# A change to a kernel

A Trainium2 kernel in raw Bass. Each change is traced through the code before it is run; then its result is given, and at the end why.

## The inputs

From the reference program:

~~~python
kernel_name = 'mk_seq_postln_d2_jaxref_r8_2a2c57'
~~~

The reference program's inputs, by name, type and shape:

~~~text
L0_attn_hidden_size: float32 [4, 256, 512]
L0_attn_Wq_c: float32 [192, 512]
L0_attn_bq_c: float32 [192]
L0_attn_Wq_up: float32 [6144, 192]
L0_attn_bq_up: float32 [6144]
L0_attn_Wkv_c: float32 [128, 512]
L0_attn_bkv_c: float32 [128]
L0_attn_Wkv_up: float32 [8192, 64]
L0_attn_bkv_up: float32 [8192]
L0_attn_Wo: float32 [512, 128]
L0_attn_bo: float32 [512]
L0_ffn_gate_wq: int32 [1376, 512]
L0_ffn_up_wq: int32 [1376, 512]
L0_ffn_down_wq: int32 [512, 1376]
L0_ffn_gate_scale: float32 [1376]
L0_ffn_up_scale: float32 [1376]
L0_ffn_down_scale: float32 [512]
L1_attn_wq: float32 [512, 6144]
L1_attn_wkv: float32 [512, 8256]
L1_attn_wo: float32 [4096, 512]
L1_ffn_W: float32 [512, 512]
L1_ffn_b: float32 [512]
L1_ffn_Wq: float32 [256, 512]
L1_ffn_Wk: float32 [256, 512]
L1_ffn_A: float32 [8, 16, 512]
L1_ffn_Bm: float32 [8, 512, 16]
~~~

## The kernel

This version passes the check below. Parts that the changes do not touch are left out, as marked.

~~~python
from contextlib import ExitStack
import numpy as np
import concourse.bass as bass
from concourse import mybir
F32 = mybir.dt.float32
F32R = mybir.dt.float32r
I32 = mybir.dt.int32
ALU = mybir.AluOpType
ACT = mybir.ActivationFunctionType
AX = mybir.AxisListType.X
P = 128
NB, S, HID = 4, 256, 512
T = NB * S
NT = T // P
KC = HID // P
HALF = 512
EPS = 1e-5
NH = 32
# ... lines 19 to 23 left out
INTER = 1376
EXACT = 256
NI = -(-INTER // P)
# ... lines 27 to 29 left out
E, DK, R = 8, 32, 16
W1H = E * DK + E * R // 2
W1F = HID + 2 * W1H
# ... lines 33 to 53 left out
    def sb(self, name, shape, dt=F32):
        return self.ctx.enter_context(self.nc.sbuf_tensor(f"{self.tag}_{name}", shape, dt))
# ... lines 56 to 60 left out
    def sem(self, name):
        return self.ctx.enter_context(self.nc.semaphore(f"{self.tag}_{name}"))
def build(nc, io):
    with ExitStack() as ctx:
# ... lines 65 to 76 stand in the diff
            "tick": k.sem("tick"),
            "ln": {n: k.sem(n) for n in ("st", "mv", "add", "rs", "xn", "t", "hi", "lo")},
            "m": {"st": k.sb("st", [P, NT, 6]), "mv": k.sb("mv", [P, NT, 2]), "rs": k.sb("rs", [P, NT]),
                  "mh": k.sb("mh", [P, 4])},
# ... lines 81 to 98 left out
        with ExitStack() as later:
            kit("l", later).sb("homes", [P, attn1.words])
            with ExitStack() as m:
                end = FFN1(kit("e", m), io, g, raw, norm2)
            with ExitStack() as m:
                attn1.run(kit("c", m), norm1, norm2, ffn0, end)
def head_weights(k):
    return {"w": k.sb("w", [P, W0]), "wv": k.sb("wv", [P, VH]), "w_in": k.sem("w0_in"), "wv_in": k.sem("wv_in")}
def tail_weights(k):
    def each(name, shape, dt=F32):
# ... lines 109 to 117 stand in the diff
def attention0_prepare(nc, k, io, g, accs, first):
    res, ident = g["res"], g["ident"]
# ... lines 120 to 127 stand in the diff
        wraw = t.sb("wraw", [P, KC, 3 * P])
        whi = t.sb("whi", [P, KC, 3 * P], F32R)
        wlo = t.sb("wlo", [P, KC, 3 * P], F32R)
        kvraw = t.sb("kvraw", [P, T])
        bias = t.sb("bias", [P, 3])
        zero = t.sb("zero", [P, P])
        bv = t.sb("bv", [P, NH])
        bo = t.sb("bo", [P, HID])
# ... lines 136 to 146 left out
        with nc.Block() as block:
            @block.sync
            def _(sp):
                for n, c in pieces:
# ... lines 151 to 153 left out
                    tok = slice(n * HALF, (n + 1) * HALF)
# ... lines 155 to 159 left out
                sp.dma_start(bo[:, :], io["bo0"][None, :].to_broadcast([P, HID])).then_inc(s_res, 16)
                sp.dma_start(res[:, :, :], io["x"].rearrange("(t p) n -> p t n", p=P)).then_inc(s_res, 16)
                sp.dma_start(bv[:, :], io["bv0"]).then_inc(s_bv, 16)
                sp.dma_start(g["wo"][:, :], io["wo0"]).then_inc(s_bv, 16)
            @block.gpsimd
            def _(pool):
# ... lines 166 to 172 left out
                for j in range(NT):
                    pool.tensor_tensor(res[:, j, :], res[:, j, :], bo[:, :], ALU.add).then_inc(s_pre, 1)
            @block.scalar
            def _(act):
                def x_hi(n):
                    tok = slice(n * HALF, (n + 1) * HALF)
# ... lines 179 to 187 left out
                for i, (m, n) in enumerate(chunks):
                    tok = slice(n * HALF, (n + 1) * HALF)
# ... lines 190 to 199 left out
                for n in range(2):
                    act.wait_ge(s_tr, n + 1)
                    src = banks[2 + n][:, :].rearrange("p (t l) -> p t l", l=P)
                    act.activation(cs[:, 4 * n:4 * n + 4, 0:KVL], src[:, :, 0:KVL], ACT.Identity).then_inc(s_chi, 1)
            @block.vector
            def _(dve):
                for i, (n, c) in enumerate(pieces):
# ... lines 207 to 210 left out
                    tok = slice(n * HALF, (n + 1) * HALF)
# ... lines 212 to 215 left out
                for i, (m, n) in enumerate(chunks):
                    tok = slice(n * HALF, (n + 1) * HALF)
# ... lines 218 to 226 left out
                for n in range(2):
                    dve.wait_ge(s_chi, n + 1)
                    src = banks[2 + n][:, :].rearrange("p (t l) -> p t l", l=P)
                    dve.tensor_tensor(cs[:, 4 * n:4 * n + 4, KVL:P], src[:, :, 0:KVL],
                                      f32(cs[:, 4 * n:4 * n + 4, 0:KVL]), ALU.subtract).then_inc(s_clo, 1)
                dve.wait_ge(s_bv, 32)
                dve.tensor_reduce(g["bvs"][:, :], bv[:, :], AX, ALU.add).then_inc(s_clo, 1)
            @block.tensor
            def _(pe):
                for i, (m, n) in enumerate(chunks):
                    need(pe, s_lo, i - 1)
                    tok = slice(n * HALF, (n + 1) * HALF)
# ... lines 239 to 256 left out
    return dict(qa=qa, qb=qb, kv=kv, cs=cs)
def attention0_heads(nc, k, io, g, lat, acc, first, tail, norm, ffn, after, attn1):
    qa, qb, kv, cs = lat["qa"], lat["qb"], lat["kv"], lat["cs"]
    ident = g["ident"]
    NS, NPAIR = NB * NH, 2 * NH
    OUT0 = 2 * (2 * TAIL0 + TAIL - 1) + 8
# ... lines 263 to 283 stand in the diff
        bo = t.ps("bo")
        s_w, s_wv, s_tick = first["w_in"], first["wv_in"], g["tick"]
        s_gmm, s_graw, s_gpool, s_ghi, s_glo = (k.sem(x) for x in ("g_mm", "g_raw", "g_pool", "g_hi", "g_lo"))
        s_qmm, s_qhi, s_qlo = k.sem("q_mm"), k.sem("q_hi"), k.sem("q_lo")
# ... lines 288 to 290 left out
        s_wvh, s_wvl, s_om = k.sem("wv_hi"), k.sem("wv_mix"), k.sem("om")
        s_odup = [k.sem(f"o_dup{i}") for i in range(2)]
        s_os, s_mm, s_add, s_y, s_mag1, s_magT = (k.sem(x) for x in ("os", "mm", "add", "y", "mag1", "magT"))
        res, wo, os = g["res"], g["wo"], tail["os"]
        turned = [acc[0], bq]
        banks = [bs[0], bs[1], bt[0], bt[1]]
        sync, scalar, vector, gpsimd, tensor = ffn.programs(norm, after, attn1, bo, acc[1], banks, turned, s_y)
# ... lines 298 to 323 left out
        def merged_weights(h):
            i = tail_index(h)
            return (gms, gb) if i is None else (tail["gms"][i], tail["gb"][i])
# ... lines 327 to 337 left out
        with nc.Block() as block:
            @block.sync
            def _(sp):
# ... lines 341 to 344 left out
                def fetch_wv(h):
                    need(sp, s_wvl, 2 * h)
                    sp.dma_start(wv[:, :], io["wv_head0"][bass.ds(h, 1), :, :].rearrange("a p n -> (a p) n"))\
                      .then_inc(s_wv, 16)
                def fetch_part(h):
                    need(sp, s_mag, h)
                    sp.dma_start(part[:, :], parts[bass.ds(h, 1), :, :].rearrange("a p n -> (a p) n"))\
# ... lines 352 to 428 left out
            def _(act):
# ... lines 430 to 447 left out
                def outs(p, par):
                    act.wait_ge(s_pv, 2 * p + 2)
                    act.activation(o[par][0][:, :], bo[:, :], ACT.Identity).then_inc(s_ohi, 1)
# ... lines 451 to 492 left out
            def _(dve):
# ... lines 494 to 514 left out
                def inverse(s, b):
                    dve.wait_ge(s_exp, s + 1)
                    dve.reciprocal(rinv[b][:, :], rsum[b][:, :]).then_inc(s_inv, 1)
# ... lines 518 to 564 left out
                def largest():
                    magT = tail["magT"]
                    dve.wait_ge(s_magT, 1)
                    dve.tensor_reduce(magT[:, 0:1], bs[0][0:1, 0:P], AX, ALU.max).then_inc(s_mag1, 1)
                    dve.wait_ge(s_mag1, 2)
                    dve.tensor_scalar(g["largest"][:, :], magT[:, 0:1], 1e6, None, ALU.min).then_inc(s_mag1, 1)
# ... lines 571 to 585 left out
            def _(pe):
# ... lines 587 to 644 left out
                def out(j):
# ... lines 646 to 654 left out
                    pe.matmul((banks[j - 4] if c else turned[j % 2])[:, :], os[:, j * P:(j + 1) * P], wo[:, :],
# ... lines 656 to 703 left out
class Norm:
    def __init__(self, g, nth):
        self.res, self.xT, self.ident, self.m, self.s = g["res"], g["xT"], g["ident"], g["m"], g["ln"]
        self.tiles, self.halves = nth * NT, nth * 2
    def stats(self, dve, j, ready):
        dve.wait_ge(*ready)
        dve.bn_stats(self.m["st"][:, j, :], self.res[:, j, :]).then_inc(self.s["st"], 1)
    def spread(self, dve, q):
        dve.wait_ge(self.s["st"], self.tiles + 4 * q + 4)
        for j in range(4 * q, 4 * q + 4):
            dve.bn_aggr(self.m["mv"][:, j, :], self.m["st"][:, j, :]).then_inc(self.s["mv"], 1)
        dve.wait_ge(self.s["mv"], self.tiles + 4 * q + 4)
        var = self.m["mv"][:, 4 * q:4 * q + 4, 1]
        dve.tensor_scalar(var, var, EPS, None, ALU.add).then_inc(self.s["add"], 1)
    def power(self, pool, q):
        pool.wait_ge(self.s["add"], self.halves + q + 1)
        pool.tensor_tensor(self.m["rs"][:, 4 * q:4 * q + 4], self.m["mv"][:, 4 * q:4 * q + 4, 1],
                           self.m["mh"][:, :], ALU.pow).then_inc(self.s["rs"], 1)
    def scale(self, dve, j):
        dve.wait_ge(self.s["rs"], self.halves + j // 4 + 1)
        dve.tensor_scalar(self.res[:, j, :], self.res[:, j, :], self.m["mv"][:, j, 0:1], self.m["rs"][:, j:j + 1],
# ... lines 725 to 743 left out
    def split_until(self, j):
        return self.s["lo"], self.tiles + j + 1
class FFN0:
    def __init__(self, nc, k, io, g):
# ... lines 748 to 756 stand in the diff
        self.s_whi = [k.sem(f"w{i}_hi") for i in range(3)]
        self.s_wlo = [k.sem(f"w{i}_lo") for i in range(3)]
        self.s_mm = [k.sem(f"mm{i}") for i in range(3)]
        self.s_res = k.sem("res")
    def load(self, sp, n, i, pieces):
        for j in pieces:
            need(sp, self.s_wlo[j], n)
            sp.dma_start(self.wi[:, j, :], self.io["w_ffn0"][bass.ds(i, 1), :, j * HID:(j + 1) * HID]
                         .rearrange("a p n -> (a p) n")).then_inc(self.s_in[j], 16)
    def first_loads(self, sp):
        self.load(sp, 0, 0, (0, 1, 2))
        sp.dma_start(self.gs[:, :], self.io["gate_scale"]).then_inc(self.s_sc, 16)
        sp.dma_start(self.us[:, :], self.io["up_scale"]).then_inc(self.s_sc, 16)
        sp.dma_start(self.ds[:, :], self.io["down_scale"][None, :].to_broadcast([P, HID])).then_inc(self.s_sc, 16)
    def hi(self, act, j, n):
        act.wait_ge(self.s_in[j], 16 * n + 16)
        need(act, self.s_mm[j], n)
        act.activation(self.ws[0][:, j, :], self.wi[:, j, :], ACT.Identity).then_inc(self.s_whi[j], 1)
    def lo(self, dve, j, n):
        dve.wait_ge(self.s_whi[j], n + 1)
        dve.tensor_tensor(self.ws[1][:, j, :], self.wi[:, j, :], f32(self.ws[0][:, j, :]), ALU.subtract)\
# ... lines 778 to 784 left out
    def take(self, dve, c):
        dve.wait_ge(self.s_mm[2], (c + 1) * NI)
        need(dve, self.s_res, 4 * c)
        for j in range(4):
            dve.tensor_tensor(self.g["y"][:, j, :], self.bd[j][:, :], self.ds[:, :], ALU.mult).then_inc(self.s_y, 1)
    def programs(self, before, after, attn1, bg, bu, bd, turned, s_oy):
        k, g = self.k, self.g
        wi, ws, gs, us, ds = self.wi, self.ws, self.gs, self.us, self.ds
# ... lines 793 to 799 left out
        N = 2 * NI
        peeled = {0, 1, 2, 3, 4, *range(NI, NI + 6), N - 1}
        first_round = {2: (before, 1), NI + 3: (after, 0)}
        def norm_part(n, part):
            for start, (norm, q) in first_round.items():
                if isinstance(n, int) and n == start + part:
                    return norm, q
            return None, None
        def norm_turns(pe, n):
            for part in range(2):
                norm, q = norm_part(n, part)
                if norm:
                    for i in range(2):
                        norm.turn(pe, 4 * q + 2 * part + i, turned)
        def norm_splits(split, eng, n):
            for part in range(2):
                norm, q = norm_part(n, part + 1)
                if norm:
                    for i in range(2):
                        j = 4 * q + 2 * part + i
# ... lines 820 to 823 left out
        def rounds(eng, round_):
            for c in range(2):
                lo, hi = c * NI, (c + 1) * NI
# ... lines 827 to 835 left out
        def sync(sp):
            def loads(n, i):
                if isinstance(n, int) and n in (2, NI + 1):
                    sp.wait_ge(s_mm[0], 1)
                    attn1.load_qk(sp, int(n > 2))
                if isinstance(n, int) and n in (3, NI):
# ... lines 842 to 844 left out
                if not isinstance(n, int) or n > 1:
                    self.load(sp, n - 1, NI - 1 if isinstance(n, int) and n == NI else i - 1, (2,))
            rounds(sp, loads)
            self.load(sp, N - 1, NI - 1, (2,))
        def scalar(act):
# ... lines 850 to 854 left out
            def round_(n, i):
# ... lines 856 to 859 left out
                if has(n, N):
                    act.wait_ge(s_mm[0], n + 1)
                    act.activation(sg[:, :], bg[:, :], ACT.Silu, scale=gs[:, bass.ds(i, 1)]).then_inc(s_sg, 1)
# ... lines 863 to 867 left out
        def vector(dve):
            dve.wait_ge(s_sc, 48)
            def round_(n, i):
# ... lines 871 to 877 left out
                if isinstance(n, int) and n == NI + 2:
# ... lines 879 to 889 left out
                if has(n, N):
# ... lines 891 to 895 left out
                    dve.scalar_tensor_tensor(out=h[:, :], in0=bu[:, :], scalar=us[:, bass.ds(i, 1)], in1=sg[:, :],
# ... lines 897 to 912 left out
        def tensor(pe, first):
# ... lines 914 to 921 left out
            def wide(j, bank, n, tok):
                pe.wait_ge(s_wlo[j], n + 1)
                for kc in range(KC):
                    w = tuple(x[:, j, kc * P:(kc + 1) * P] for x in ws)
                    m = products(bank[:, :], w, (xhi[:, kc, tok], xlo[:, kc, tok]), False, kc == 0, kc == KC - 1)
                m.then_inc(s_mm[j], 1)
            def down(n):
                first = isinstance(n, int) and n % NI == 0
                pe.wait_ge(s_hlo, n + 1)
                pe.wait_ge(s_wlo[2], n + 1)
                for j in range(4):
                    hh = tuple(x[:, j * P:(j + 1) * P] for x in hs)
                    m = products(bd[j][:, :], (ws[0][:, 2, :], ws[1][:, 2, :]), hh, True, first, False)
                m.then_inc(s_mm[2], 1)
            half = [0]
            def round_(n, i):
                if isinstance(n, int):
                    half[0] = n // NI
                tok = slice(half[0] * HALF, (half[0] + 1) * HALF)
                if isinstance(n, int) and n in (0, NI):
                    pe.wait_ge(*before.split_until(NT - 1 if n else 3))
# ... lines 943 to 948 left out
                if isinstance(n, int) and n == NI + 1:
# ... lines 950 to 964 left out
class Attention1:
    A11, S2, A12, S3, S1, A22, S4, A21 = range(8)
    BLOCK = 2 * P
    PIECE = 2 * HID
    GROUPS = ((0, 1), (1, 3), (3, 5), (5, 7))
    def __init__(self, nc, k, io, g, ffn_raw):
        self.nc, self.k, self.io, self.g, self.ffn_raw = nc, k, io, g, ffn_raw
# ... lines 972 to 981 stand in the diff
        self.sw = tuple(k.sb(f"sw_{z}", [P, 7 * n], F32R) for z in ("hi", "lo"))
        wo_last = k.under("wo_last", [P, 2, self.PIECE], F32R)
        self.wo_last = (wo_last[:, 0, :], wo_last[:, 1, :])
# ... lines 985 to 991 left out
    def load_qk(self, sp, h):
        need(sp, self.s_wlo, 4 * h)
        w = self.io["w_qk1"][bass.ds(h, 1), :, :, :].rearrange("a p i n -> (a p) i n")
# ... lines 995 to 997 left out
    def load(self, sp, n, gr):
        need(sp, self.s_volo[n], gr)
        sp.dma_start(self.raw[n][:, :], self.io[f"w_{n}1"][bass.ds(gr, 1), :, :].rearrange("a p n -> (a p) n"))\
# ... lines 1001 to 1024 left out
    def split(self, pool, n, gr, used=()):
# ... lines 1026 to 1029 left out
        hi, lo = self.wo_last if n == "o" and isinstance(gr, int) and gr == NG - 1 else self.ws[n]
# ... lines 1031 to 1043 left out
    def first_blocks(self, pool, norm):
        pool.wait_ge(*norm.split_until(3))
        xhi, xlo = (f32(x[:, :, 0:HALF]) for x in self.g["xT"])
# ... lines 1047 to 1049 left out
    def run(self, k, before, after, ffn0, end):
# ... lines 1051 to 1056 left out
        NSTEP = NB * NH
        qk = [k.sb(f"qk{i}", [P, 2, 2, T], F32R) for i in range(2)]
        v = tuple(k.sb(f"v_{z}", [P, NT, 2 * DV], F32R) for z in ("hi", "lo"))
        traw = k.under("traw", [P, 4, 2, HALF])
# ... lines 1061 to 1071 stand in the diff
        bo = [k.ps(f"bo{i}") for i in range(2)]
        s_x, s_y, s_copy, s_sum, s_sumhi, s_sumlo, s_khi, s_klo = (
            k.sem(n) for n in ("x", "y", "copy", "sum", "sum_hi", "sum_lo", "k_hi", "k_lo"))
        s_vmm, s_vhi, s_vlo, s_omm, s_oadd = (k.sem(n) for n in ("vmm", "vhi", "vlo", "omm", "oadd"))
# ... lines 1076 to 1086 left out
                group(gr)
            group(NG - 1)
            epilogue()
        def in_last(gr):
# ... lines 1091 to 1100 stand in the diff
            if isinstance(s, int) and s >= 8 * (NG - 1):
                return o_last[hd][z][:, tok]
            return oT[z][:, hd, tok]
        turned = [bo[0], bo[1], bt, bs[1]]
        late = range(4, NT)
        with nc.Block() as block:
            @block.sync
            def _(sp):
# ... lines 1109 to 1127 left out
                end.sync(sp)
            @block.gpsimd
            def _(pool):
# ... lines 1131 to 1135 left out
                def unit(gr, hd):
                    h = 2 * gr + hd
                    to = qk[1 - hd]
                    first, second = slice(0, HALF), slice(HALF, T)
# ... lines 1140 to 1173 left out
                def epilogue():
# ... lines 1175 to 1178 left out
                    end.gpsimd(pool)
                sweep(pool, prologue, unit, epilogue)
            @block.scalar
            def _(act):
# ... lines 1183 to 1189 left out
                def normalise(s, t):
                    act.wait_ge(s_inv, s + 1)
                    x = pr[t % 2]
                    for i, cols in enumerate((slice(0, P), slice(P, 3 * P))):
                        m = act.activation(x[:, cols], x[:, cols], ACT.Identity, scale=rinv[t % 2][:, i:i + 1])
                    m.then_inc(s_norm, 1)
                def probs(s):
                    act.wait_ge(s_tmm, s + 1)
                    act.activation(pt[0], bt[:, 0:3 * P], ACT.Identity).then_inc(s_thi, 1)
                def out_rest(s, t):
                    act.wait_ge(s_pv, s + 1)
                    need(act, s_osum, s)
                    act.activation(o1, bo[t % 2][:, 2 * P:3 * P], ACT.Identity).then_inc(s_orest, 1)
# ... lines 1203 to 1222 left out
                def key_hi(h, par):
                    act.wait_ge(s_x, 4 * h + 4)
                    act.activation(qk[par][:, 0, 1, 0:HALF], bx[:, :], ACT.Identity).then_inc(s_khi, 1)
# ... lines 1226 to 1228 left out
                def prologue():
                    value_hi(0, 0, bv)
# ... lines 1231 to 1233 left out
                    value_hi(1, 1, bv)
# ... lines 1235 to 1240 left out
                    value_hi(3, 3, bv)
# ... lines 1242 to 1250 left out
                def unit(gr, hd):
                    h = 2 * gr + hd
                    for t in range(NB):
# ... lines 1254 to 1256 left out
                        if hd == 1 and t and has(gr + 1, NG):
                            value_hi(4 * gr + 4 + t - 1, t - 1, bv)
                        if hd == 0 and t == 0 and not (isinstance(gr, int) and gr == 0):
                            value_hi(4 * gr + 3, 3, bv)
# ... lines 1261 to 1279 left out
                def epilogue():
                    out_rest(NSTEP - 1, 3)
                    outs(NSTEP - 1, 1, 3)
                    end.scalar(act)
                sweep(act, prologue, unit, epilogue)
            @block.vector
            def _(dve):
# ... lines 1287 to 1298 left out
                def inverse(s, t):
                    dve.wait_ge(s_exp, s + 1)
                    dve.reciprocal(rinv[t % 2][:, :], rsum[t % 2][:, :]).then_inc(s_inv, 1)
                def probs(s):
                    dve.wait_ge(s_thi, s + 1)
                    dve.tensor_tensor(pt[1], bt[:, 0:3 * P], f32(pt[0]), ALU.subtract).then_inc(s_tlo, 1)
                def out_sum(s, t):
                    dve.wait_ge(s_orest, s + 1)
                    out = bo[t % 2][:, P:2 * P]
                    dve.tensor_tensor(out, out, o1, ALU.add).then_inc(s_osum, 1)
                def outs(s, hd, b):
# ... lines 1310 to 1313 left out
                    dve.tensor_tensor(out_home(s, 1, hd, tok), bo[b % 2][:, 0:S], f32(out_home(s, 0, hd, tok)),
                                      ALU.subtract).then_inc(s_olo, 1)
                def value_lo(n, b, bank):
                    dve.wait_ge(s_vhi, n + 1)
                    dve.tensor_tensor(v[1][:, 2 * b:2 * b + 2, :], bank[:, :].rearrange("p (a n) -> p a n", a=2),
                                      f32(v[0][:, 2 * b:2 * b + 2, :]), ALU.subtract).then_inc(s_vlo, 1)
                def add_out(n, j, bank):
# ... lines 1321 to 1326 stand in the diff
                def total(h, i):
                    n = (0, 2, 1)[i]
                    dve.wait_ge(s_y, 3 * h + i + 1)
                    dve.wait_ge(s_copy, 3 * h + n + 1)
                    if i == 1:
                        m = dve.tensor_tensor(y[:, n, :], by[:, :], y[:, n, :], ALU.add)
                    else:
                        m = dve.scalar_tensor_tensor(out=y[:, n, :], in0=by[:, :], scalar=SCALE1, in1=y[:, n, :],
                                                     op0=ALU.mult, op1=ALU.add)
                    m.then_inc(s_sum, 1)
                def key_lo(h, par):
                    dve.wait_ge(s_khi, h + 1)
                    dve.tensor_tensor(qk[par][:, 1, 1, 0:HALF], bx[:, :], f32(qk[par][:, 0, 1, 0:HALF]),
# ... lines 1340 to 1355 left out
                def prologue():
                    ffn0.take(dve, 1)
                    for j in late:
                        if j == NT - 2:
                            value_lo(0, 0, bv)
# ... lines 1361 to 1365 left out
                    value_lo(1, 1, bv)
# ... lines 1367 to 1376 left out
                    value_lo(3, 3, bv)
# ... lines 1378 to 1383 left out
                def unit(gr, hd):
                    h = 2 * gr + hd
                    for t in range(NB):
# ... lines 1387 to 1389 left out
                        if hd == 1 and t and has(gr + 1, NG):
                            value_lo(4 * gr + 4 + t - 1, t - 1, bv)
                        if hd == 0 and t == 0 and not (isinstance(gr, int) and gr == 0):
                            value_lo(4 * gr + 3, 3, bv)
# ... lines 1394 to 1401 left out
                        if hd == 0 and not in_last(gr) and has(gr - 1, NG):
                            add_out(8 * (gr - 1) + 2 * t, 2 * t, bv)
# ... lines 1404 to 1407 left out
                        if hd == 0 and not in_last(gr) and has(gr - 1, NG):
                            add_out(8 * (gr - 1) + 2 * t + 1, 2 * t + 1, bv if t < 3 else by)
                        if hd == 1 and in_last(gr) and t >= 2:
                            for j in (2 * t - 4, 2 * t - 3):
                                last_stats(j)
                            if t == 3:
# ... lines 1414 to 1428 stand in the diff
            def _(pe):
                def product(h, i, slot, x, bank, start, done):
                    pe.wait_ge(s_wlo, 4 * h + i + 1)
                    n = self.BLOCK
# ... lines 1433 to 1437 left out
                def tokens(k_half, half):
                    return tuple(z[:, 2 * k_half:2 * k_half + 2, half * HALF:(half + 1) * HALF] for z in (xhi, xlo))
                def p1(h):
                    need(pe, s_klo, h)
                    product(h, 0, self.A11, tokens(0, 0), bx, True, s_x)
                def p6(h):
                    pe.wait_ge(s_copy, 3 * h + 1)
                    product(h, 1, self.S2, self.ts[1], bx, False, s_x)
                def p7(h):
                    pe.wait_ge(s_copy, 3 * h + 2)
                    product(h, 2, self.S3, self.ts[2], bx, False, s_x)
                def p4(h):
                    pe.wait_ge(s_copy, 3 * h + 3)
                    product(h, 3, self.A22, self.ts[3], bx, False, s_x)
                def p2(h):
                    need(pe, s_sum, 3 * h)
                    product(h, 1, self.A12, tokens(1, 0), by, True, s_y)
                def p5(h):
                    pe.wait_ge(s_sum, 3 * h + 1)
                    product(h, 2, self.S1, self.ts[0], by, True, s_y)
                def p3(h):
                    pe.wait_ge(s_sum, 3 * h + 2)
                    product(h, 3, self.S4, tokens(1, 1), by, False, s_y)
                def value(gr, b, i, bank):
                    pe.wait_ge(s_volo["v"], gr + 1)
                    a = (2 * b + i) * P
                    for kc in range(KC):
                        x = (xhi[:, kc, a:a + P], xlo[:, kc, a:a + P])
                        w = tuple(z[:, kc * 2 * DV:(kc + 1) * 2 * DV] for z in self.ws["v"])
# ... lines 1467 to 1469 left out
                def out(gr, j, bank):
                    pe.wait_ge(s_volo["o"], gr + 1)
                    ws = self.wo_last if in_last(gr) else self.ws["o"]
                    for hd in range(2):
                        cols = slice(j * P, (j + 1) * P)
                        o = tuple(z[:, cols] for z in o_last[hd]) if in_last(gr) else tuple(z[:, hd, cols] for z in oT)
                        w = tuple(z[:, hd * HID:(hd + 1) * HID] for z in ws)
                        m = matmul3(pe, bank[:, :], o, w, hd == 0, hd == 1)
                    m.then_inc(s_omm, 1)
                def out_last(i):
                    gr, j = last_tiles[i]
                    if i in last_bank_user:
                        pe.wait_ge(s_oadd, before_last + last_bank_user[i] + 1)
                    if gr == B:
                        pe.wait_ge(s_olo, 4 * (NH - 1) + j // 2 + 1)
                    out(gr, j, last_banks[i])
# ... lines 1486 to 1496 left out
                def turn(s, t):
                    pe.wait_ge(s_norm, s + 1)
                    need(pe, s_tlo, s)
                    for i in range(3):
                        cols = slice(i * P, (i + 1) * P)
                        m = pe.transpose(bt[:, cols], pr[t % 2][:, cols], ident[:, :])
                    m.then_inc(s_tmm, 1)
                def values(s, hd, b):
# ... lines 1505 to 1507 left out
                    matmul3(pe, bo[b % 2][:, 0:2 * P], v0, tuple(x[:, 0:2 * P] for x in pt), True, False)
                    last = pt_all[:, :, 2 * P:3 * P]
                    pe.matmul(bo[b % 2][:, P:3 * P].rearrange("p (a n) -> p a n", n=P), v1[0], last, start=False,
                              stop=False, skip_group_check=True)
                    pe.matmul(bo[b % 2][:, P:2 * P], v1[1], last[:, 0, :], start=False, stop=True,
                              skip_group_check=True).then_inc(s_pv, 1)
                def prologue():
                    p1(0)
                    pe.wait_ge(s_y0, 5)
                    for i in range(2):
                        value(0, 0, i, bv)
                    p2(0)
                    pe.wait_ge(s_vlo, 1)
                    for i in range(2):
                        value(0, 1, i, bv)
                    for j in late:
                        before.turn(pe, j, turned)
                    pe.wait_ge(*before.split_until(NT - 3))
                    for i in range(2):
                        value(0, 2, i, bs[0])
                    pe.wait_ge(*before.split_until(NT - 1))
                    pe.wait_ge(s_vlo, 2)
                    for i in range(2):
                        value(0, 3, i, bv)
# ... lines 1532 to 1545 left out
                def unit(gr, hd):
                    h = 2 * gr + hd
                    for t in range(NB):
# ... lines 1549 to 1557 left out
                        def tile(i):
                            if hd == 0 and not in_last(gr) and has(gr - 1, NG):
                                if t + i == 0:
                                    pe.wait_ge(s_vlo, 4 * gr + 4)
                                elif t + i < 4:
                                    pe.wait_ge(s_oadd, 8 * (gr - 1) + 2 * t + i)
                                elif has(h + 1, NH):
                                    pe.wait_ge(s_sum, 3 * h + 6)
                                out(gr - 1, 2 * t + i, bv if t + i < 4 else by)
                            if hd == 1 and has(gr + 1, NG):
                                if t + i == 0:
                                    need(pe, s_oadd, 8 * gr)
                                if i == 0:
                                    pe.wait_ge(s_vlo, 4 * gr + 4 + t)
                                value(gr + 1, t, i, bv)
# ... lines 1573 to 1580 left out
                        if t < 3 and has(h + 1, NH):
                            if hd == 1 and t == 0:
                                need(pe, s_oadd, 8 * gr)
                            (p2, p5, p3)[t](h + 1)
                        tile(1)
                        if in_last(gr):
                            if (hd, t) == (0, 3):
                                pe.wait_ge(s_sum, 3 * NH)
                            for i in last_steps.get((hd, t), ()):
                                out_last(i)
# ... lines 1591 to 1602 stand in the diff
    return {"in": [k.sem(f"in{c}") for c in range(KC + 1)], "s_hi": k.sem("whi"), "s_lo": k.sem("wlo")}
def ffn1_weights(raw, k):
    n = KC * W1F + HID
    with k.nc.sbuf_tensor(f"{k.tag}_ffn_lo", [P, n], F32R) as lo:
        raw["lo"] = lo
    with ExitStack() as ctx:
        e = Kit(k.nc, ctx, k.tag)
        raw["w"], raw["hi"], raw["b"] = e.sb("ffn_w", [P, n]), e.sb("ffn_hi", [P, n], F32R), e.sb("ffn_b", [P, HID])
def ffn1_part(raw, c):
    cols = slice(c * W1F, c * W1F + (W1F if c < KC else HID))
# ... lines 1613 to 1621 left out
def ffn1_loads(sp, io, raw):
    for c in range(KC):
        sp.dma_start(ffn1_part(raw, c)[0], io["w_ffn1"][c * P:(c + 1) * P, :]).then_inc(raw["in"][c], 16)
    sp.dma_start(ffn1_part(raw, KC)[0], io["bm1"]).then_inc(raw["in"][KC], 16)
    sp.dma_start(raw["b"][:, :], io["b1"][None, :].to_broadcast([P, HID])).then_inc(raw["in"][KC], 16)
class FFN1:
    def __init__(self, k, io, g, raw, norm):
# ... lines 1629 to 1647 stand in the diff
        s_x, s_xb, s_tx, s_xhi, s_xlo = (k.sem(n) for n in ("x", "xb", "tx", "xhi", "xlo"))
        s_bq, s_bk, s_r, s_q, s_gate, s_ex, s_wh, s_tw, s_whT, s_whl = (
            k.sem(n) for n in ("bq", "bk", "r", "q", "gate", "ex", "wh", "tw", "whT", "whl"))
        s_end, s_var, s_rs, s_yo = (k.sem(n) for n in ("end", "var", "rs", "yo"))
# ... lines 1652 to 1655 left out
        def rounds(eng, round_):
            for t in (0, 1):
                round_(t, t, 0)
            with eng.Fori(1, NT // 2 - 1) as i:
                for u in range(2):
                    round_(2 * i + u, u, i)
            for t in (NT - 2, NT - 1, NT):
                round_(t, t % 2, t // 2)
        def sync(sp):
            def store(t, u, i):
                if has(t, NT):
                    sp.wait_ge(s_yo, t + 1)
                    sp.dma_start(out[bass.ds(t, 1), :, :].rearrange("a p n -> (a p) n"), yo[u][:, :])\
# ... lines 1669 to 1672 left out
            for stored in s_out:
                sp.wait_ge(stored, 16 * (NT // 2 + 1))
        def gpsimd(pool):
# ... lines 1676 to 1679 left out
            def round_(t, u, i):
                if has(t + 1, NT):
# ... lines 1682 to 1684 left out
                if has(t - 1, NT):
                    pool.wait_ge(s_var, t)
                    pool.tensor_tensor(rs[:, :], mv[:, 1:2], m["mh"][:, 0:1], ALU.pow).then_inc(s_rs, 1)
            with_bias(0, 0)
            rounds(pool, round_)
        def scalar(act):
            def xhi(t, u):
                act.wait_ge(s_tx, t + 1)
                act.activation(xT[u][0][:, :], bx[:, :], ACT.Identity).then_inc(s_xhi, 1)
            def round_(t, u, i):
                if has(t, NT):
                    act.wait_ge(s_bq, t + 1)
                    act.activation(qs[:, :], bq[u][:, 0:E * DK], ACT.Identity).then_inc(s_q, 1)
                if has(t - 1, NT):
# ... lines 1699 to 1701 left out
                if has(t + 1, NT):
                    xhi(t + 1, 1 - u)
                if has(t, NT):
                    act.wait_ge(s_gate, NGATE * t + 4)
                    act.activation(ex[:, :], sc[:, :], ACT.Exp, bias=nms[:, :], scale=inv, accum_out=sm[:, :])\
# ... lines 1707 to 1709 left out
        def begin(dve, t, u):
            if isinstance(t, int) and t == 0:
                dve.wait_ge(norm.s["rs"], norm.halves + 1)
            need(dve, s_tx, t - 1)
            need(dve, s_xb, t - 1)
            row = res[:, bass.ds(t, 1), :].rearrange("p a n -> p (a n)")
            mean = m["mv"][:, bass.ds(t, 1), 0]
            dve.tensor_scalar(x[u][:, :], row, mean, m["rs"][:, bass.ds(t, 1)], ALU.subtract, ALU.mult)\
               .then_inc(s_x, 1)
        def xlo(dve, t, u):
            dve.wait_ge(s_xhi, t + 1)
            dve.tensor_tensor(xT[u][1][:, :], bx[:, :], f32(xT[u][0][:, :]), ALU.subtract).then_inc(s_xlo, 1)
        def vector(dve, added):
# ... lines 1723 to 1725 left out
            def gates_and_end(t, u, before):
                a, b = NGATE * t, NEND * (t - 1)
                now, last = has(t, NT), has(t - 1, NT)
                v = 1 - u
                if now:
                    dve.wait_ge(s_q, t + 1)
                    dve.wait_ge(s_bk, t + 1)
                    dve.tensor_tensor(prod[:, :], bk[u][:, 0:E * DK], qs[:, :], ALU.mult).then_inc(s_gate, 1)
# ... lines 1734 to 1737 left out
                if now:
                    after(s_gate, a + 1)
                    dve.tensor_reduce(sc[:, :], prod[:, :].rearrange("p (e d) -> p e d", e=E), AX, ALU.add)\
                       .then_inc(s_gate, 1)
                if last:
                    after(s_end, b + 1)
                    dve.bn_stats(st[:, :], y[:, :]).then_inc(s_end, 1)
                if now:
                    after(s_gate, a + 2)
                    dve.tensor_reduce(nm[:, :], sc[:, :], AX, ALU.max, negate=True).then_inc(s_gate, 1)
                if last:
                    after(s_end, b + 2)
                    dve.bn_aggr(mv[:, :], st[:, :]).then_inc(s_end, 1)
                if now:
                    after(s_gate, a + 3)
                    dve.tensor_scalar(nms[:, :], nm[:, :], inv, None, ALU.mult).then_inc(s_gate, 1)
                if last:
                    after(s_end, b + 3)
                    dve.tensor_scalar(mv[:, 1:2], mv[:, 1:2], EPS, None, ALU.add).then_inc(s_var, 1)
                if has(t + 1, NT):
                    xlo(dve, t + 1, 1 - u)
                if now:
                    dve.wait_ge(s_ex, t + 1)
                    plain(dve, g["tick"])
                    dve.reciprocal(ri[:, :], sm[:, :]).then_inc(s_gate, 1)
                    after(s_gate, a + 5)
                    dve.tensor_scalar(gate[:, :], ex[:, :], ri[:, 0:1], None, ALU.mult).then_inc(s_gate, 1)
# ... lines 1765 to 1800 left out
        def first(pe):
            pe.wait_ge(s_xlo, 1)
            pe.wait_ge(raw["s_lo"], KC)
            wide(pe, bq[0], 0, HID, W1H, True).then_inc(s_bq, 1)
        def tensor(pe):
            def round_(t, u, i):
                if has(t, NT) and not (isinstance(t, int) and t == 0):
                    pe.wait_ge(s_xlo, t + 1)
                    need(pe, s_wh, 2 * t - 2)
                    wide(pe, bq[u], u, HID, W1H, True).then_inc(s_bq, 1)
# ... lines 1811 to 1814 left out
                if has(t, NT):
                    wide(pe, bk[u], u, HID + W1H, W1H, True).then_inc(s_bk, 1)
# ... lines 1817 to 1827 left out
        self.begin, self.xlo, self.turn, self.first = begin, xlo, turn, first
        self.sync, self.gpsimd, self.scalar, self.vector, self.tensor = sync, gpsimd, scalar, vector, tensor
def _lay_out(i):
# ... lines 1831 to 1879 left out
    A = a["L1_ffn_A"].reshape(E * R, HID).T
# ... lines 1881 to 1885 left out
def kernel(**inputs):
# ... lines 1887 to 1890 left out
    io = {n[3:]: nc.dram_tensor(n, x.shape, mybir.dt.from_np(x.dtype), kind="ExternalInput").ap()
          for n, x in arrays.items()}
    io["out"] = nc.dram_tensor("out", (T, HID), F32, kind="ExternalOutput").ap()
# ... lines 1894 to 1896 left out
~~~

## The check

Each version is built for the chip and then run in the instruction-level simulator with its race detector on. The run must end, and the outputs must be finite and agree with the reference within bounds. A version can fail by a data race, a semaphore race, a deadlock, NaN or inf, wrong values, a read of memory that it has not written, or a refusal by the build. The simulator fills memory that was never written with NaN and refuses most reads of bytes that still belong to an earlier tile.

## Change 1, to the kernel above

~~~diff
--- before.py
+++ after.py
@@ -65,12 +65,12 @@
         k = Kit(nc, ctx, "g")
         g = {
             "res": k.sb("res", [P, NT, HID]),
+            "bvs": k.sb("bvs", [P, 1]),
             "xT": (k.sb("xT_hi", [P, KC, T], F32R), k.sb("xT_lo", [P, KC, T], F32R)),
             "ident": k.sb("ident", [P, P]),
             "o_last": k.under("o_last", [P, 2, T], F32R),
             "y": k.sb("y", [P, 4, HID]),
             "wo": k.sb("wo", [P, HID]),
-            "bvs": k.sb("bvs", [P, 1]),
             "mag": k.sb("mag", [P, NH]),
             "mag1": k.sb("mag1", [P, 1]),
             "largest": k.sb("largest", [1, 1], I32),
@@ -109,9 +109,8 @@
         return [k.sb(f"{name}{i}", shape, dt) for i in range(TAIL)]
     return {"w": k.sb("w", [P, TAIL, W0]), "wv": k.sb("wv", [P, TAIL, VH]), "in": k.sem("in"),
             "gms": list(zip(each("gm_hi", [P, 2, P], F32R), each("gm_lo", [P, 2, P], F32R))),
-            "gb": each("gb", [P, 1]),
             "wvs": list(zip(each("wv_hi", [P, VH], F32R), each("wv_mix", [P, VH], F32R))),
-            "os": k.sb("os", [P, T]), "magT": k.sb("magT", [1, P])}
+            "os": k.sb("os", [P, T]), "gb": each("gb", [P, 1]), "magT": k.sb("magT", [1, P])}
 def fetch_head(sp, io, first, h):
     sp.dma_start(first["w"][:, :], io["w_head0"][bass.ds(h, 1), :, :].rearrange("a p n -> (a p) n"))\
       .then_inc(first["w_in"], 16)
@@ -120,8 +119,10 @@
     xhi, xlo = g["xT"]
     qa = (k.sb("qa_hi", [P, T], F32R), k.sb("qa_lo", [P, T], F32R))
     qb = k.sb("qb", [P, T], F32R)
+    cs = k.sb("cs", [P, NT, P], F32R)
+    k.sb("gap0", [P, 16])
     kv = (k.sb("kv_hi", [P, T], F32R), k.sb("kv_lo", [P, T], F32R))
-    cs = k.sb("cs", [P, NT, P], F32R)
+    k.sb("gap1", [P, 48])
     with ExitStack() as ctx:
         t = Kit(nc, ctx, "p")
         xraw = t.sb("xraw", [P, KC, T])
@@ -263,21 +264,21 @@
     with ExitStack() as ctx:
         t = Kit(nc, ctx, "h")
         w, wv = first["w"], first["wv"]
-        part = t.sb("part", [P, NI * 3 * HID // NH], I32)
         parts = io["w_ffn0"].rearrange("i p n -> (i p n)").rearrange("(h q m) -> h q m", h=NH, q=P)
         s_part, s_mag = k.sem("part_in"), k.sem("mag")
         wvs = (t.sb("wv_hi", [P, VH], F32R), t.sb("wv_mix", [P, VH], F32R))
         gm = t.sb("gm", [P, 2, P])
         gms = (t.sb("gm_hi", [P, 2, P], F32R), t.sb("gm_lo", [P, 2, P], F32R))
-        gb = t.sb("gb", [P, 1])
-        terms = t.sb("terms", [P, P])
         q = [(t.sb(f"q{i}_hi", [P, HALF], F32R), t.sb(f"q{i}_lo", [P, HALF], F32R)) for i in range(2)]
         o = [(t.sb(f"o{i}_hi", [P, HALF], F32R), t.sb(f"o{i}_mix", [P, HALF], F32R)) for i in range(2)]
+        gb = t.sb("gb", [P, 16])[:, 0:1]
         pr = [t.sb(f"pr{i}", [P, 2, S]) for i in range(NB)]
         pt = [(t.sb(f"pt{i}_hi", [P, 2, S], F32R), t.sb(f"pt{i}_lo", [P, 2, S], F32R)) for i in range(NB)]
         nmax = [t.sb(f"nmax{i}", [P, 2]) for i in range(NB)]
         rsum = [t.sb(f"rsum{i}", [P, 2]) for i in range(NB)]
         rinv = [t.sb(f"rinv{i}", [P, 2]) for i in range(NB)]
+        part = t.sb("part", [P, NI * 3 * HID // NH], I32)
+        terms = t.sb("terms", [P, P])
         bq = t.ps("bq")
         bs = [t.ps(f"bs{i}") for i in range(2)]
         bt = [t.ps(f"bt{i}") for i in range(2)]
@@ -748,9 +749,10 @@
         self.nc, self.io, self.g = nc, io, g
         self.wi = k.sb("wi", [P, 3, HID], I32)
         self.ws = (k.sb("w_hi", [P, 3, HID], F32R), k.sb("w_lo", [P, 3, HID], F32R))
-        self.gs, self.us, self.ds = k.sb("gs", [P, NI]), k.sb("us", [P, NI]), k.sb("ds", [P, HID])
         self.sg, self.h = k.sb("sg", [P, HALF]), k.sb("h", [P, HALF])
         self.hs = (k.sb("h_hi", [P, HALF], F32R), k.sb("h_lo", [P, HALF], F32R))
+        self.ds = k.sb("ds", [P, HID])
+        self.gs, self.us = (k.sb(n, [P, 32])[:, 0:NI] for n in ("gs", "us"))
         self.k = k
         self.s_sc = k.sem("sc_in")
         self.s_in = [k.sem(f"w{i}_in") for i in range(3)]
@@ -972,10 +974,12 @@
         self.raw = {n: k.sb(f"raw_{n}", [P, self.PIECE]) for n in ("v", "o")}
         first = k.under("first", [P, 2, 2, HALF])
         self.b11, self.b21 = first[:, 0, :, :], first[:, 1, :, :]
-        self.ws = {n: (k.sb(f"w{n}_hi", [P, self.PIECE], F32R), k.sb(f"w{n}_lo", [P, self.PIECE], F32R))
-                   for n in ("o", "v")}
+        self.ws = {"o": (k.sb("wo_hi", [P, self.PIECE], F32R), k.sb("wo_lo", [P, self.PIECE], F32R))}
+        k.sb("gap0", [P, 16])
+        self.ws["v"] = (k.sb("wv_hi", [P, self.PIECE], F32R), k.sb("wv_lo", [P, self.PIECE], F32R))
+        k.sb("gap1", [P, 48])
         n = self.BLOCK
-        self.words = 6 * self.PIECE + 8 * 2 * HALF + 14 * n + 8 * n
+        self.words = 64 + 6 * self.PIECE + 8 * 2 * HALF + 14 * n + 8 * n
         ffn1_weights(ffn_raw, k)
         ts = k.sb("ts", [P, 4, 2, 2, HALF], F32R)
         self.ts = [tuple(ts[:, i, z, :, :] for z in range(2)) for i in range(4)]
@@ -1061,11 +1065,11 @@
         oT_all = k.sb("oT", [P, 2, 2, T], F32R)
         oT = (oT_all[:, 0, :, :], oT_all[:, 1, :, :])
         pr = [k.sb(f"pr{i}", [P, 3 * P]) for i in range(2)]
+        rinv = [k.sb(f"rinv{i}", [P, 2]) for i in range(2)]
         pt_all = k.sb("pt", [P, 2, 3 * P], F32R)
         pt = (pt_all[:, 0, :], pt_all[:, 1, :])
         nmax = [k.sb(f"nmax{i}", [P, 2]) for i in range(2)]
         rsum = [k.sb(f"rsum{i}", [P, 2]) for i in range(2)]
-        rinv = [k.sb(f"rinv{i}", [P, 2]) for i in range(2)]
         bx, by, bv = (k.ps(n) for n in ("bx", "by", "bv"))
         bs = [k.ps(f"bs{i}") for i in range(2)]
         bt = k.ps("bt")
@@ -1091,10 +1095,10 @@
             return isinstance(gr, int) and gr == NG - 1
         A, B = NG - 2, NG - 1
         last_tiles = ((A, 0), (A, 1), (A, 2), (A, 3), (A, 4), (B, 0), (B, 1), (A, 5), (B, 2), (B, 3),
-                      (A, 6), (B, 4), (B, 5), (A, 7), (B, 6), (B, 7))
-        last_banks = (bv, by, bx) * 4 + (bv, by, bv, by)
-        last_bank_user = {**{i: i - 3 for i in range(3, 13)}, 13: 10, 14: 12, 15: 13}
-        last_steps = {(0, 3): (0, 1), (1, 0): (2, 3), (1, 1): (4, 5, 6), (1, 2): (7, 8, 9), (1, 3): (10, 11, 12)}
+                      (B, 4), (B, 5), (A, 6), (A, 7), (B, 6), (B, 7))
+        last_banks = (bv, by, bx) * 4 + (bv, by, bt, bo[0])
+        last_bank_user = {i: i - 3 for i in range(3, 14)}
+        last_steps = {(0, 3): (0, 1), (1, 0): (2, 3), (1, 1): (4, 5, 6), (1, 2): (7, 8, 9), (1, 3): (10, 11)}
         before_last = NT * A
         o_last = ((self.ws["v"][0], self.ws["v"][1]), (g["o_last"][:, 0, :], g["o_last"][:, 1, :]))
         def out_home(s, z, hd, tok):
@@ -1321,6 +1325,8 @@
                     dve.wait_ge(s_omm, n + 1)
                     dve.tensor_tensor(res[:, j, :], bank[:, :], res[:, j, :], ALU.add).then_inc(s_oadd, 1)
                 def add_last(i):
+                    if i >= 14:
+                        dve.wait_ge(s_oadd, before_last + i - 1)
                     add_out(before_last + i, last_tiles[i][1], last_banks[i])
                 def last_stats(j):
                     after.stats(dve, j, (s_oadd, before_last + last_tiles.index((B, j)) + 1))
@@ -1414,15 +1420,16 @@
                                 after.spread(dve, 0)
                         if in_last(gr):
                             for i in last_steps.get((hd, t), ()):
-                                if i == 12:
-                                    end.begin(dve, 0, 0)
                                 add_last(i)
                 def epilogue():
                     out_sum(NSTEP - 1, 3)
                     outs(NSTEP - 1, 1, 3)
+                    end.begin(dve, 0, 0)
+                    add_last(12)
+                    add_last(13)
                     end.xlo(dve, 0, 0)
-                    for i in range(13, 16):
-                        add_last(i)
+                    add_last(14)
+                    add_last(15)
                     end.vector(dve, (s_oadd, NT * NG))
                 sweep(dve, prologue, unit, epilogue)
             @block.tensor
@@ -1591,12 +1598,11 @@
                         pe.wait_ge(s_vlo, 4 * gr + t + 1)
                         values(s, hd, t)
                 def epilogue():
-                    pe.wait_ge(s_oadd, before_last + 12)
+                    for i in (12, 13, 14):
+                        out_last(i)
                     end.turn(pe, 0, 0)
-                    out_last(13)
+                    out_last(15)
                     end.first(pe)
-                    out_last(14)
-                    out_last(15)
                     end.tensor(pe)
                 sweep(pe, prologue, unit, epilogue)
 def ffn1_raw(k):
@@ -1629,19 +1635,19 @@
         res, ident, m = g["res"], g["ident"], g["m"]
         ws = [ffn1_part(raw, c)[1:] for c in range(KC)]
         bm = ffn1_part(raw, KC)[1:]
-        st, mv, rs = k.sb("st2", [P, 6]), k.sb("mv2", [P, 2]), k.sb("rs2", [P, 1])
         x = [k.sb(f"x{i}", [P, HID]) for i in range(2)]
         xb = [k.sb(f"xb{i}", [P, HID]) for i in range(2)]
         xT = [(k.sb(f"xT{i}_hi", [P, HID], F32R), k.sb(f"xT{i}_lo", [P, HID], F32R)) for i in range(2)]
         qs = k.sb("qs", [P, E * DK])
         prod = k.sb("prod", [P, E * DK])
-        sc, nm, nms, ex = k.sb("sc", [P, E]), k.sb("nm", [P, 1]), k.sb("nms", [P, 1]), k.sb("ex", [P, E])
-        sm, ri = k.sb("sm", [P, 1]), k.sb("ri", [P, 1])
-        gate = k.sb("gate", [P, E])
         wh = k.sb("wh", [P, E, R])
         whT = (k.sb("whT_hi", [P, P], F32R), k.sb("whT_lo", [P, P], F32R))
         y = k.sb("y", [P, HID])
         yo = [k.sb(f"yo{i}", [P, HID]) for i in range(2)]
+        st, mv, rs = k.sb("st2", [P, 6]), k.sb("mv2", [P, 2]), k.sb("rs2", [P, 1])
+        sc, nm, nms, ex = k.sb("sc", [P, E]), k.sb("nm", [P, 1]), k.sb("nms", [P, 1]), k.sb("ex", [P, E])
+        sm, ri = k.sb("sm", [P, 1]), k.sb("ri", [P, 1])
+        gate = k.sb("gate", [P, E])
         bx, bw, bq1, bq0, bk0, bk1, br0, br1 = (k.ps(n) for n in (
             "bx", "bw", "bq1", "bq0", "bk0", "bk1", "br0", "br1"))
         bq, bk, br = (bq0, bq1), (bk0, bk1), (br0, br1)
~~~

### Trace

1. Hunks in order.
- g: `bvs` moves ahead of `xT`.
- `tail_weights`: `gb` moves behind `os`.
- `attention0_prepare`: `cs` precedes `kv`; unused `gap0` (16 words) and `gap1` (48).
- `attention0_heads`: `part`, `terms` move to the end; `gb` becomes a column of a 16-word tensor.
- FFN0: `gs`, `us` become slices of 32 words, placed with `ds` behind `hs`.
- Attention1: `ws` built o first, with gaps; `words` gains 64.
- `run`: `rinv` moves ahead of `pt`.
- Last tiles: (A,6),(A,7) go to 12, 13 and (B,4),(B,5) to 10, 11; banks 12..15 are bv, by, bt, bo[0]; bank users cover 3..13; step (1,3) loses i=12.
- DVE: a new wait for i>=14; the epilogue is reordered. PE: the wait on `before_last + 12` is removed; the order is 12, 13, 14, turn, 15, first.
- FFN1: small tensors move behind `yo`.

2. Do the layout moves break an overlay? `o_last` is 2*1024 = 2048 words and is still followed by `y`, 4*512 = 2048. `first` is 2*2*512 = 2048 and is still followed by `wo_hi`, `wo_lo`, 2*1024. If `under` means "shares with the next allocation", both pairs still match; its body is left out. `traw` (4096) is still followed by `oT` (4096).

3. `words`: raw 2*1024 plus ws 4*1024 is 6*PIECE; gaps 16+48 = 64; `ts` is 4*2*2*512 = 8192 = 8*2*HALF; `sw` is 14n; 8n remain for the left-out part. The sum matches, so `homes` covers the shifted buffers. Attention0 now gives qa 2048 + qb 1024 + cs 1024 = 4096, gap 16, kv 2048, gap 48, which mirrors raw+wo, gap, wv, gap. Whether the two overlay stands in left-out lines; the lengths agree.

4. Slices: `gs[:, bass.ds(i, 1)]` and `self.gs[:, :]` now index an access pattern of 11 columns in a row of 32. The partition step is still one row, so the operand is legal as a scalar and as a DMA target. `gb` likewise. The total space cannot be formed; growth is a few hundred bytes per partition.

5. FFN1 is built in a stack closed before `run`, so its buffers probably share bytes with `run`'s. x, xb and xT are 4*512 + 4*512 = 4096 words, exactly `qk0` (2*2*1024) if the bases coincide. Head 31 is in `qk[1]`, since unit hd prepares the next head in `qk[1 - hd]`. `begin` writing x[0] therefore hits bytes of head 30, which are dead. The moved small tensors fall inside `qk1`, written only after step 127's scores, whose results were consumed before `outs(NSTEP - 1, 1, 3)`.

6. Accumulation in `res`: each (B,j) add must follow the (A,j) add. NG = 16, `before_last` = 8*14 = 112. i=10 (B,4): PE waits for user 7, s_oadd >= 120, adds 0..7 done, which includes (A,4) at 4. i=11 (B,5): user 8, >= 121, includes (A,5) at 7. i=14 (B,6): the new wait is >= 112+13, adds 0..12 done, (A,6) at 12 included. i=15: >= 126, (A,7) at 13 included. i=5, 6, 8, 9 wait for users 2, 3, 5, 6, which cover A tiles 0..3. All are closed by counts.

7. Banks of the last tiles. i=12 uses bv, user 9 (bv); i=13 uses by, user 10 (by). i=14 uses bt: its last readers are the scalar and vector `probs` of step 127. `gr == B` makes PE wait s_olo >= 4*31 + 3 + 1 = 128, and `outs(127)` depends on `values(127)`, which consumes both halves of `pt`. i=15 uses bo[0], last used by step 126; s_olo >= 128 includes its DVE read, and the scalar reads come before that.

8. The removed wait protected bx, last used by i=11. Does `end.turn(pe, 0, 0)` overwrite bx before add 11 has read it? The DVE issues add 11 in step (1,3), then `out_sum`, `outs`, `begin`. The turn must consume `x`, written by `begin`, which raises s_x, and out_last(14) also waits s_olo 128, raised behind add 11. The Trainium skill states that VectorE is strict FIFO and that the next op does not start until the pipe empties, so a later op's completion follows add 11's read. `normalise` likewise puts one increment on the last of two activations. This closes.

9. Deadlock? PE 12 needs adds 0..9, PE 13 needs add 10, both in units. PE 14 needs `outs(127)`, which stands behind `out_sum` and ahead of `begin` and the adds in the DVE epilogue. The turn needs `begin`, which comes before add 12 and waits only for s_rs of half 0, from stats of tiles 0..3 (indices 5, 6, 8, 9). `end.xlo` needs xhi after the turn, and the turn does not need adds 12, 13. Add 14 needs PE 14, issued before the turn. Add 15 needs PE 15, before `first`; `first` needs s_xlo 1. No cycle. `last_stats` recomputes its index from the tuple.

10. FFN1's banks against the last adds: if PSUM is given in order, bx=bx, bw=by, bq1=bv, bq0=bs0, bk0=bs1, bk1=bt, br0=bo[0], br1=bo[1]. `first` writes bq0=bs0, free. Round 0 writes bk0=bs1, free. bk1=bt comes in round 1, after s_xlo 2, which needs DVE work behind add 15. Is br0=bo[0] written in round 0 before add 15 reads it? s_xlo 1 stands before add 14, so `first` does not cover it. The br write is in left-out lines (1811-1814 or 1817-1827). If turn(1) precedes it, that needs s_x 2, which `end.vector(dve, (s_oadd, NT * NG))` issues behind all the adds; this would close it. The printed lines do not decide.

11. Weighing: counts, banks and order close on the printed lines. The riskiest new access is add 15's read of bo[0] beside FFN1's br0; otherwise the bx overwrite, closed by `begin` standing behind add 11. The forecast is a pass, with a data race on bo[0] as the alternative.

Verdict before the run: it passes the check (chance of passing: 66 in 100).

### Result

The version passed the check. It also gave the right result on a Trainium2 chip.

## Why change 1 passed

A near version failed with a data race:

~~~text
RaceCondition: Single-core race (core 0)
READ(g_res) without proper synchronization with prior op WRITE(g_res) which is DVE instruction #2345, but this READ is only synchronized with DVE instructions through #2344.
Prior Instruction I-6156 : DVE TensorTensor wait:S[c_omm]>=125 out=[dt.float32@g_res_set+3072:[[4096, 128], [1, 512]]] in=[dt.float32@c_bv_set:[[512, 128], [1, 512]], dt.float32@g_res_set+3072:[[4096, 128], [1, 512]]] op=AluOpType.add  update:S[c_oadd]++1
[cut]
~~~

From that version to this one:

~~~diff
--- before.py
+++ after.py
@@ -1326,4 +1326,6 @@
                     dve.tensor_tensor(res[:, j, :], bank[:, :], res[:, j, :], ALU.add).then_inc(s_oadd, 1)
                 def add_last(i):
+                    if i >= 14:
+                        dve.wait_ge(s_oadd, before_last + i - 1)
                     add_out(before_last + i, last_tiles[i][1], last_banks[i])
                 def last_stats(j):
~~~

The tightest place is residual tile 6, which takes two of the last adds: i=12 is (A,6) and i=14 is (B,6). Each add reads and writes `res[:, j, :]`. `last_bank_user` covers 3..13, so PE tile 14 waits for no `s_oadd`, and `s_omm` therefore tells the DVE nothing about add 12. `end.xlo` does not help either: its chain goes back to `end.begin`, which stands before `add_last(12)`.

The order comes from `dve.wait_ge(s_oadd, before_last + i - 1)`. For i=14 that is 112+13 = 125, adds 0..12 done; for i=15 it is 126, adds 0..13, so (A,7) at 13 precedes (B,7).

The near version lacks those two lines. Its message names the earlier write: `wait:S[c_omm]>=125` is n=124, so i=12, and offset 3072 = 6*512 is tile 6. The unnamed reader is likely add 14. "only synchronized with DVE instructions through #2344" fits `end.begin`, the DVE op just before add 12.

The rule is that one DVE op is not ordered after an earlier one on the same bytes without a wait or an explicit drain. The Trainium skill also says the drain that follows every DVE op does not make such a read safe, but one intervening DVE op removed the stale read; harm to the near version on a chip is not run.

The trace in hindsight. Step 6 decided it: "the new wait is >= 112+13, adds 0..12 done, (A,6) at 12 included", and 126 for i=15. Both recount correctly.

Step 8 overstates with "the next op does not start until the pipe empties": the Trainium skill adds that a next op that is not held starts earlier. The bx order rests on the strict FIFO and on `s_olo` 128.

Step 11 ranks bo[0] and bx as riskiest, while the near version broke at tile 6.

The result settles step 10's open doubt: no race on bo[0] was reported. Steps 2, 3 and 5 rest on left-out bodies and on assumed overlays, and steps 8 and 10 on the bank order and the unseen `turn`; the pass agrees with them.

To carry over. When the order of accumulating adds or their banks changes, check for each pair of adds into one tile that a wait or an explicit drain covers the first add; where the bank-reuse wait is gone, same-engine program order did not satisfy the race detector.
